# A change to a kernel

A Trainium2 kernel in Tile for eight cores. Each change is traced through the code before it is run; then its result is given, and at the end why.

## The inputs

From the reference program:

~~~python
kernel_name = 'mk_seq_preln_d1_jaxref_r8_c4ad2c'
~~~

The reference program's inputs, by name, type and shape, before any split over the cores:

~~~text
L0_attn_x: bfloat16 [8, 512, 128]
L0_attn_Wq: bfloat16 [128, 16, 64]
L0_attn_bq: bfloat16 [16, 64]
L0_attn_Wk: bfloat16 [128, 16, 64]
L0_attn_bk: bfloat16 [16, 64]
L0_attn_Wv: bfloat16 [128, 16, 64]
L0_attn_bv: bfloat16 [16, 64]
L0_attn_Wo: bfloat16 [16, 64, 128]
L0_attn_bo: bfloat16 [128]
L0_attn_gamma: bfloat16 [128]
L0_attn_beta: bfloat16 [128]
L0_ffn_router_w: bfloat16 [64, 128]
L0_ffn_e_bias: bfloat16 [64]
L0_ffn_Wg: bfloat16 [64, 128, 64]
L0_ffn_Wu: bfloat16 [64, 128, 64]
L0_ffn_Wd: bfloat16 [64, 64, 128]
L0_ffn_SWg: bfloat16 [128, 128]
L0_ffn_SWu: bfloat16 [128, 128]
L0_ffn_SWd: bfloat16 [128, 128]
~~~

## The kernel

This version passes the check below.

~~~python
import concourse.bass as bass
import concourse.tile as tile
from concourse import mybir
BF = mybir.dt.bfloat16
F32 = mybir.dt.float32
FH = mybir.dt.float16
I32 = mybir.dt.int32
ALU = mybir.AluOpType
AF = mybir.ActivationFunctionType
AX = mybir.AxisListType
ET = mybir.EngineType
def input_shard_spec():
    return {"L0_attn_x": (("core_a", "core_b", "hbm"), None, None)}
def kernel(tc, ins, outs):
    nc = tc.nc
    out = outs[0]
    I = {k[3:]: v for k, v in ins.items()}
    with tc.tile_pool(name="const", bufs=1) as const, tc.tile_pool(name="work", bufs=1) as work, \
            tc.tile_pool(name="rot", bufs=2) as rot:
        fin = const.tile([128, 4, 128], BF, name="fin")
        with tc.manual_schedule(engines={ET.PE, ET.Activation, ET.DVE, ET.Pool}):
            body(tc, nc, I, const, work, rot, fin)
        every = const.tile([128, 8, 512], BF, name="every")
        with tc.collective(replica_groups=[list(range(8))], shared_outs=[every[:]], sems=1) as cc:
            (recv,) = cc.sems
            inc = cc.remote_dma_broadcast_einops(every[:], fin[:].rearrange("p t d -> p (t d)"), remote_sem=recv,
                                                 repeat="R p f -> S p R f")
            cc.wait_inc(recv, inc, acquire=[every[:]])
        nc.sync.dma_start(out=out.rearrange("r (p t) d -> p r (t d)", t=4), in_=every[:])
def body(tc, nc, I, const, work, rot, fin):
    V_, S_, P_, T_ = nc.vector, nc.scalar, nc.gpsimd, nc.tensor
    def load(name, shape, src, eng=nc.sync):
        t = const.tile(shape, BF, name=name)
        eng.dma_start(out=t[:], in_=src)
        return t
    xt = load("xt", [128, 4, 128], I["attn_x"].rearrange("b (p t) d -> p (b t) d", t=4))
    wk = load("wk", [128, 1024], I["attn_Wk"].rearrange("d h k -> d (h k)"))
    wq = load("wq", [128, 1024], I["attn_Wq"].rearrange("d h k -> d (h k)"))
    bstk = const.tile([24, 128], BF, name="bstk")
    for n, nm in enumerate(("attn_bq", "attn_bk", "attn_bv")):
        nc.sync.dma_start(out=bstk[8 * n:8 * n + 8, :], in_=I[nm].rearrange("(c h) k -> c (h k)", h=2))
    wv = load("wv", [128, 1024], I["attn_Wv"].rearrange("d h k -> d (h k)"))
    bc = {}
    for nm, n in (("attn_bo", 128), ("attn_beta", 128), ("attn_gamma", 128), ("ffn_e_bias", 64)):
        bc[nm] = load("bc_" + nm, [128, n], I[nm][:].partition_broadcast(128))
    wo = load("wo", [128, 8, 128], I["attn_Wo"].rearrange("(c h) k d -> (h k) c d", h=2))
    rwn = load("rwn", [64, 128], I["ffn_router_w"][:, :])
    sg = load("sg", [128, 128], I["ffn_SWg"][:, :])
    su = load("su", [128, 128], I["ffn_SWu"][:, :])
    sd = load("sd", [128, 128], I["ffn_SWd"][:, :])
    wg = const.tile([128, 64, 64], BF, name="wg")
    wu = const.tile([128, 64, 64], BF, name="wu")
    wd = const.tile([128, 32, 128], BF, name="wd")
    for q in range(4):
        e = slice(16 * q, 16 * q + 16)
        nc.sync.dma_start(out=wg[:, e, :], in_=I["ffn_Wg"][e].rearrange("e h i -> h e i"))
        nc.sync.dma_start(out=wu[:, e, :], in_=I["ffn_Wu"][e].rearrange("e h i -> h e i"))
        nc.sync.dma_start(out=wd[:, 8 * q:8 * q + 8, :], in_=I["ffn_Wd"][e].rearrange("(c e) i h -> (e i) c h", e=2))
    epst = const.tile([128, 2], F32, name="epst")
    V_.memset(epst[:, 0:1], 1e-5)
    V_.memset(epst[:, 1:2], 1e-3)
    zero = const.tile([128, 512], BF, name="zero")
    V_.memset(zero[:], 0.0)
    pre = const.tile([128, 2], F32, name="pre")
    S_.activation(out=pre[:], in_=epst[:], func=AF.Ln)
    S_.activation(out=pre[:], in_=pre[:], func=AF.Exp)
    ident = const.tile([128, 128], BF, name="ident")
    P_.memset(ident[:], 0.0)
    P_.affine_select(out=ident[:], in_=ident[:], compare_op=ALU.not_equal, fill=1.0, base=0,
                     pattern=[[-1, 128]], channel_multiplier=1)
    identh = const.tile([128, 128], FH, name="identh")
    P_.tensor_copy(out=identh[:], in_=ident[:])
    V = [[const.tile([128, 8, 65], FH, name=f"V{s}{n}") for n in range(2)] for s in range(4)]
    for s in range(4):
        for n in range(2):
            P_.memset(V[s][n][:, :, 64:65], 1.0)
    identf = const.tile([128, 128], F32, name="identf")
    P_.tensor_copy(out=identf[:], in_=ident[:])
    def stats(src, nt, nm):
        st = work.tile([128, nt, 6], F32, name="st_" + nm)
        mv = work.tile([128, nt, 2], F32, name="mv_" + nm)
        for t in range(nt):
            V_.bn_stats(out=st[:, t, :], in_=src[:, t, :])
        for t in range(nt):
            V_.bn_aggr(out=mv[:, t, :], in_=st[:, t, :])
        return mv
    def rsqrt_act(mv, nt, ei, nm):
        rs = work.tile([128, nt], F32, name="rs_" + nm)
        S_.activation(out=rs[:], in_=mv[:, :, 1], func=AF.Ln, bias=epst[:, ei:ei + 1])
        S_.activation(out=rs[:], in_=rs[:], func=AF.Exp, scale=-0.5)
        return rs
    def rsqrt_newton(mv, nt, eps, nm):
        v = work.tile([128, nt], F32, name="nv_" + nm)
        a = work.tile([128, nt], F32, name="na_" + nm)
        rs = work.tile([128, nt], F32, name="rs_" + nm)
        V_.tensor_scalar(out=v[:], in0=mv[:, :, 1], scalar1=eps, scalar2=None, op0=ALU.add)
        V_.tensor_scalar(out=a[:].bitcast(I32), in0=v[:].bitcast(I32), scalar1=1, scalar2=None, op0=ALU.logical_shift_right)
        V_.tensor_scalar(out=rs[:].bitcast(I32), in0=a[:].bitcast(I32), scalar1=-1, scalar2=0x5f3759df, op0=ALU.mult, op1=ALU.add)
        for _ in range(3):
            V_.scalar_tensor_tensor(out=a[:], in0=rs[:], scalar=-0.5, in1=rs[:], op0=ALU.mult, op1=ALU.mult)
            V_.tensor_tensor(out=a[:], in0=a[:], in1=v[:], op=ALU.mult)
            V_.scalar_tensor_tensor(out=rs[:], in0=a[:], scalar=1.5, in1=rs[:], op0=ALU.add, op1=ALU.mult)
        return rs
    ps_x_cm = tc.psum_pool(name="ps_x", bufs=1)
    ps_x = ps_x_cm.__enter__()
    ps_a_cm = tc.psum_pool(name="ps_a", bufs=2)
    ps_a = ps_a_cm.__enter__()
    warm = ps_a.tile([128, 2, 512], F32, tag="s")
    for _ in range(11):
        T_.matmul(warm[:, 0, :], lhsT=zero[:, 0:128], rhs=zero[:], start=True, stop=True)
    mv0 = stats(xt, 4, "x")
    rs0 = rsqrt_act(mv0, 4, 0, "x")
    h = const.tile([128, 4, 128], FH, name="h")
    hT = const.tile([128, 512], FH, name="hT")
    ph = ps_x.tile([128, 512], FH, tag="t")
    for t in range(4):
        V_.tensor_scalar(out=h[:, t, :], in0=xt[:, t, :], scalar1=mv0[:, t, 0:1], scalar2=rs0[:, t:t + 1],
                         op0=ALU.subtract, op1=ALU.mult)
        T_.transpose(ph[:, 128 * t:128 * t + 128], h[:, t, :], identh[:])
    bT = const.tile([128, 24], F32, name="bT")
    V_.tensor_copy(out=hT[:, 0:256], in_=ph[:, 0:256])
    V_.tensor_copy(out=hT[:, 256:512], in_=ph[:, 256:512])
    pb = ps_x.tile([128, 512], BF, tag="o")
    T_.transpose(pb[:, 0:24], bstk[:], ident[0:24, 0:24])
    V_.tensor_copy(out=bT[:], in_=pb[:, 0:24])
    rwT = const.tile([128, 64], BF, name="rwT")
    hb = const.tile([128, 4, 128], F32, name="hb")
    for t in range(4):
        P_.tensor_scalar(out=hb[:, t, :], in0=xt[:, t, :], scalar1=mv0[:, t, 0:1], scalar2=rs0[:, t:t + 1],
                         op0=ALU.subtract, op1=ALU.mult)
    P_.tensor_tensor(out=hb[:], in0=hb[:], in1=bc["attn_bo"][:].unsqueeze(1).to_broadcast([128, 4, 128]), op=ALU.add)
    xb = const.tile([128, 4, 128], F32, name="xb")
    P_.tensor_tensor(out=xb[:], in0=xt[:], in1=bc["attn_beta"][:].unsqueeze(1).to_broadcast([128, 4, 128]), op=ALU.add)
    K = [const.tile([128, 512], FH, name=f"K{j}") for j in range(8)]
    Q = {}
    P = {}
    ctx = {}
    ctxT = [[const.tile([128, 256], FH, name=f"ctxT{u}{j}") for j in range(8)] for u in range(2)]
    rden = const.tile([128, 16, 4], F32, name="rden")
    sc = {}
    def kproj(j, on_act=False):
        ps = ps_a.tile([128, 512], F32, tag="p", name="pk")
        T_.matmul(ps[:], lhsT=wk[:, 128 * j:128 * j + 128], rhs=hT[:], start=True, stop=True)
        if on_act:
            S_.activation(out=K[j][:], in_=ps[:], func=AF.Identity, bias=bT[:, 8 + j:9 + j])
        else:
            V_.tensor_scalar(out=K[j][:], in0=ps[:], scalar1=bT[:, 8 + j:9 + j], scalar2=None, op0=ALU.add)
    def qproj(u, j):
        ps = ps_a.tile([128, 512], F32, tag="p", name="pq")
        T_.matmul(ps[:, 0:256], lhsT=wq[:, 128 * j:128 * j + 128], rhs=hT[:, 256 * u:256 * u + 256], start=True, stop=True)
        q = rot.tile([128, 256], FH, tag="Q", bufs=4, name="Q")
        V_.tensor_scalar(out=q[:], in0=ps[:, 0:256], scalar1=bT[:, j:j + 1], scalar2=None, op0=ALU.add)
        Q[u, j] = q
    def vproj(s, n, on_act=False):
        ps = ps_a.tile([128, 512], F32, tag="p", name="pv")
        T_.matmul(ps[:], lhsT=hT[:, 128 * s:128 * s + 128], rhs=wv[:, 512 * n:512 * n + 512], start=True, stop=True)
        o, i = V[s][n][:, :, 0:64], ps[:].rearrange("p (h k) -> p h k", k=64)
        if on_act:
            S_.copy(out=o, in_=i)
        else:
            V_.tensor_copy(out=o, in_=i)
    def scores(m):
        u, j, sp = m // 16, (m % 16) // 2, m % 2
        ps = ps_a.tile([128, 2, 512], F32, tag="s", name="sc")
        for s in range(2):
            for a in range(2):
                T_.matmul(ps[:, a, 256 * s:256 * s + 256],
                          lhsT=K[j][64 * a:64 * a + 64, 128 * (2 * sp + s):128 * (2 * sp + s) + 128],
                          rhs=Q[u, j][64 * a:64 * a + 64, :], start=True, stop=True)
        sc[m] = ps
    def expo(m):
        p = rot.tile([128, 2, 2, 256], BF, tag="P", bufs=7, name="P")
        S_.activation(out=p[:].rearrange("p a s q -> p a (s q)"), in_=sc.pop(m)[:], func=AF.Exp, scale=0.125)
        P[m] = p
    def pv(u, j):
        po = ps_x.tile([128, 2, 2, 65], F32, tag="o", name="po")
        for a in range(2):
            for qt in range(2):
                for s in range(4):
                    T_.matmul(po[:, a, qt, :], lhsT=P[16 * u + 2 * j + s // 2][:, a, s % 2, 128 * qt:128 * qt + 128],
                              rhs=V[s][j // 4][:, (2 * j + a) % 8, :], start=(s == 0), stop=(s == 3))
        r = rden[:, 8 * u + j, :].rearrange("p (a q) -> p a q", a=2)
        V_.reciprocal(out=r, in_=po[:, :, :, 64])
        c = rot.tile([128, 2, 2, 64], FH, tag="ctx", bufs=3, name="ctx")
        V_.tensor_tensor(out=c[:].rearrange("p t a k -> p a t k"), in0=po[:, :, :, 0:64],
                         in1=r.unsqueeze(3).to_broadcast([128, 2, 2, 64]), op=ALU.mult)
        ctx[u, j] = c
    def trc(u, j):
        pt = ps_x.tile([128, 256], FH, tag="t", name="pt")
        for qt in range(2):
            T_.transpose(pt[:, 128 * qt:128 * qt + 128], ctx[u, j][:, qt, :, :].rearrange("p h k -> p (h k)"), identh[:])
        V_.tensor_scalar(out=ctxT[u][j][:], in0=pt[:], scalar1=bT[:, 16 + j:17 + j], scalar2=None, op0=ALU.add)
    pa = {}
    def womm(u, js):
        if u not in pa:
            pa[u] = ps_a.tile([128, 2, 128], F32, tag="p", name="pa")
        for j in js:
            for qt in range(2):
                T_.matmul(pa[u][:, qt, :], lhsT=ctxT[u][j][:, 128 * qt:128 * qt + 128], rhs=wo[:, j, :],
                          start=(j == 0 and qt == 0), stop=(j == 7), skip_group_check=True)
    x1 = [const.tile([128, 2, 128], F32, name=f"x1{u}") for u in range(2)]
    h2T = [const.tile([128, 256], BF, name=f"h2T{u}") for u in range(2)]
    cb = [const.tile([128, 32, 256], BF, name=f"cb{u}") for u in range(2)]
    def chain(u):
        y = work.tile([128, 2, 128], F32, name=f"y{u}")
        h2 = work.tile([128, 2, 128], F32, name=f"h2{u}")
        h2L = work.tile([128, 256], BF, name=f"h2L{u}")
        sig = work.tile([128, 2, 64], F32, name=f"sig{u}")
        sfc = work.tile([128, 2, 64], F32, name=f"sfc{u}")
        st = {}
        TT = V_.tensor_tensor
        tl = lambda nm, *shape: work.tile([128, *shape], F32, name=f"{nm}{u}")
        def rsq(mv, ei, nm):
            return rsqrt_act(mv, 2, ei, nm) if u == 0 else rsqrt_newton(mv, 2, (1e-5, 1e-3)[ei], nm)
        def c1():
            TT(out=y[:], in0=pa[u][:], in1=hb[:, 2 * u:2 * u + 2, :], op=ALU.add)
            st["mv"] = stats(y, 2, f"y{u}")
        def c2():
            st["rs"] = rsq(st["mv"], 1, f"y{u}")
            for t in range(2):
                V_.scalar_tensor_tensor(out=x1[u][:, t, :], in0=y[:, t, :], scalar=st["mv"][:, t, 0:1], in1=bc["attn_gamma"][:],
                                        op0=ALU.subtract, op1=ALU.mult)
        def c3():
            for t in range(2):
                V_.scalar_tensor_tensor(out=x1[u][:, t, :], in0=x1[u][:, t, :], scalar=st["rs"][:, t:t + 1],
                                        in1=xb[:, 2 * u + t, :], op0=ALU.mult, op1=ALU.add)
            st["mv2"] = stats(x1[u], 2, f"z{u}")
        def c4():
            st["rs2"] = rsq(st["mv2"], 0, f"z{u}")
        def c5():
            st["pt"] = ps_x.tile([128, 256], F32, tag="t", name="pt2")
            for t in range(2):
                V_.tensor_scalar(out=h2[:, t, :], in0=x1[u][:, t, :], scalar1=st["mv2"][:, t, 0:1], scalar2=st["rs2"][:, t:t + 1],
                                 op0=ALU.subtract, op1=ALU.mult)
                T_.transpose(st["pt"][:, 128 * t:128 * t + 128], h2[:, t, :], identf[:])
        def c6():
            V_.tensor_copy(out=h2T[u][:], in_=st["pt"][:])
            TT(out=h2L[:], in0=st["pt"][:], in1=h2T[u][:], op=ALU.subtract)
        def c7():
            pl = ps_x.tile([128, 2, 64], F32, tag="t", name="pl")
            for t in range(2):
                T_.matmul(pl[:, t, :], lhsT=h2T[u][:, 128 * t:128 * t + 128], rhs=rwT[:], start=True, stop=False)
                T_.matmul(pl[:, t, :], lhsT=h2L[:, 128 * t:128 * t + 128], rhs=rwT[:], start=False, stop=True)
            if u == 0:
                S_.activation(out=sig[:], in_=pl[:], func=AF.Exp, scale=-1.0)
            else:
                S_.activation(out=sig[:], in_=pl[:], func=AF.Tanh, scale=0.5)
        def c8():
            if u == 0:
                V_.tensor_scalar(out=sig[:], in0=sig[:], scalar1=1.0, scalar2=None, op0=ALU.add)
                V_.reciprocal(out=sig[:], in_=sig[:])
            else:
                V_.tensor_scalar(out=sig[:], in0=sig[:], scalar1=0.5, scalar2=0.5, op0=ALU.mult, op1=ALU.add)
            TT(out=sfc[:], in0=sig[:], in1=bc["ffn_e_bias"][:].unsqueeze(1).to_broadcast([128, 2, 64]), op=ALU.add)
        S = sfc[:].rearrange("p t (g e) -> p (t g) e", e=8)
        hi1, lo1, hi2, m2, l2 = tl("hi1", 16, 4), tl("lo1", 16, 4), tl("hi2", 16, 2), tl("m2", 16, 2), tl("l2", 16, 2)
        hi3, m3, l3 = tl("hi3", 16), tl("m3", 16), tl("l3", 16)
        gs, m8, gr, gm = tl("gs", 2, 12), tl("m8", 2, 8), tl("gr", 2, 12), tl("gm", 2, 8)
        msk, rep, m8b, cu, cs = tl("msk", 2, 64), tl("rep", 2, 64), tl("m8b", 2, 8), tl("cu", 2, 64), tl("cs", 2)
        P_.memset(gs[:, :, 8:12], -1e30)
        def c9():
            TT(out=hi1[:], in0=S[:, :, 0:4], in1=S[:, :, 4:8], op=ALU.max)
            TT(out=lo1[:], in0=S[:, :, 0:4], in1=S[:, :, 4:8], op=ALU.min)
            TT(out=hi2[:], in0=hi1[:, :, 0:2], in1=hi1[:, :, 2:4], op=ALU.max)
            TT(out=m2[:], in0=hi1[:, :, 0:2], in1=hi1[:, :, 2:4], op=ALU.min)
            TT(out=l2[:], in0=lo1[:, :, 0:2], in1=lo1[:, :, 2:4], op=ALU.max)
        def c10():
            TT(out=l2[:], in0=l2[:], in1=m2[:], op=ALU.max)
            TT(out=hi3[:], in0=hi2[:, :, 0], in1=hi2[:, :, 1], op=ALU.max)
            TT(out=m3[:], in0=hi2[:, :, 0], in1=hi2[:, :, 1], op=ALU.min)
            TT(out=l3[:], in0=l2[:, :, 0], in1=l2[:, :, 1], op=ALU.max)
            TT(out=l3[:], in0=l3[:], in1=m3[:], op=ALU.max)
            TT(out=gs[:, :, 0:8], in0=hi3[:].rearrange("p (t g) -> p t g", g=8), in1=l3[:].rearrange("p (t g) -> p t g", g=8), op=ALU.add)
        def c11():
            for t in range(2):
                V_.max(out=m8[:, t, :], in_=gs[:, t, 0:8])
            V_.memset(m8[:, :, 4:8], -1e30)
            for t in range(2):
                V_.match_replace(out=gr[:, t, :], in_to_replace=m8[:, t, :], in_values=gs[:, t, :], imm_value=1e30)
            V_.tensor_scalar(out=gm[:], in0=gr[:, :, 0:8], scalar1=1e30, scalar2=None, op0=ALU.is_equal)
            TT(out=msk[:].rearrange("p t (g e) -> p (t g) e", e=8), in0=S,
               in1=gm[:].rearrange("p t g -> p (t g)").unsqueeze(2).to_broadcast([128, 16, 8]), op=ALU.mult)
        def c12():
            for t in range(2):
                V_.max(out=m8b[:, t, :], in_=msk[:, t, :])
            for t in range(2):
                V_.match_replace(out=rep[:, t, :], in_to_replace=m8b[:, t, :], in_values=msk[:, t, :], imm_value=-1e30)
            V_.scalar_tensor_tensor(out=cu[:], in0=rep[:], scalar=-1e30, in1=sig[:], op0=ALU.is_equal, op1=ALU.mult)
            V_.reduce_sum(out=cs[:], in_=cu[:], axis=AX.X)
        def c13():
            V_.tensor_scalar(out=cs[:], in0=cs[:], scalar1=1e-20, scalar2=0.4, op0=ALU.add, op1=ALU.mult)
            V_.reciprocal(out=cs[:], in_=cs[:])
            coef = work.tile([128, 2, 64], BF, name=f"coef{u}")
            TT(out=coef[:], in0=cu[:], in1=cs[:].unsqueeze(2).to_broadcast([128, 2, 64]), op=ALU.mult)
            st["pc"] = ps_x.tile([64, 256], BF, tag="t", name="pc")
            for t in range(2):
                T_.transpose(st["pc"][:, 128 * t:128 * t + 128], coef[:, t, :], ident[:])
        def c14():
            cT = work.tile([64, 256], BF, name=f"cT{u}")
            V_.tensor_copy(out=cT[:], in_=st["pc"][:])
            dco = nc.dram_tensor(f"dco{u}", [64, 256], BF)
            nc.sync.dma_start(out=dco[:, :], in_=cT[:])
            dv = dco[:, :].rearrange("(c a) t -> a c t", a=2)
            for q in range(2):
                for a in range(2):
                    nc.sync.dma_start(out=cb[u][64 * a:64 * a + 64, 16 * q:16 * q + 16, :],
                                      in_=dv[a, 16 * q:16 * q + 16, :].partition_broadcast(64))
        return [c1, c2, c3, c4, c5, c6, c7, c8, c9, c10, c11, c12, c13, c14]
    def rwt():
        pr = ps_x.tile([128, 64], BF, tag="t", name="prw")
        T_.transpose(pr[:], rwn[:], ident[0:64, 0:64])
        V_.tensor_copy(out=rwT[:], in_=pr[:])
    kproj(0, on_act=True)
    qproj(0, 0)
    scores(0)
    kproj(1)
    qproj(0, 1)
    extra = {m: [] for m in range(34)}
    for m, (s, n) in {0: (0, 0), 1: (1, 0), 5: (0, 1), 6: (1, 1), 7: (2, 1), 8: (3, 1)}.items():
        extra[m].append(lambda s=s, n=n: vproj(s, n))
    extra[0].append(lambda: vproj(2, 0))
    extra[1].append(lambda: vproj(3, 0, on_act=True))
    extra[12].append(rwt)
    extra[19].append(lambda: womm(0, range(8)))
    ch0 = chain(0)
    for n, m in enumerate((20, 21, 22, 22, 23, 24, 25, 26, 27, 28, 29, 30, 31, 31)):
        extra[m].append(ch0[n])
    def jm(m, lag):
        m -= lag
        return (m // 16, (m % 16) // 2) if 0 <= m < 32 and m % 2 == 0 else None
    for m in range(32):
        if m + 1 < 32:
            scores(m + 1)
        expo(m)
        x = jm(m, -4)
        if x:
            if x[0] == 0:
                kproj(x[1])
            qproj(*x)
        x = jm(m, 2)
        if x:
            pv(*x)
        x = jm(m, 3)
        if x:
            trc(*x)
            if x[0] == 1 and x[1] >= 1:
                womm(1, [0, 1] if x[1] == 1 else [x[1]])
        for f in extra[m]:
            f()
    ch1 = chain(1)
    ps_a_box = {}
    def moe_unit(u, c, act_copy, eng, last):
        pm = ps_a_box["p"]
        sh = c < 0
        n = 1 if sh else 2
        pg = pm.tile([128, 512], F32, tag="g", bufs=3, name="pg")
        pu = pm.tile([128, 512], F32, tag="u", bufs=2, name="pu")
        for i in range(n):
            cc = 2 * c + i
            gw = sg[:] if sh else wg[:, 2 * cc:2 * cc + 2, :].rearrange("p e i -> p (e i)")
            T_.matmul(pg[:, 256 * i:256 * i + 256], lhsT=gw, rhs=h2T[u][:], start=True, stop=True)
        for i in range(n):
            cc = 2 * c + i
            uw = su[:] if sh else wu[:, 2 * cc:2 * cc + 2, :].rearrange("p e i -> p (e i)")
            T_.matmul(pu[:, 256 * i:256 * i + 256], lhsT=uw, rhs=h2T[u][:], start=True, stop=True)
        w = 256 * n
        ga = rot.tile([128, 512], BF, tag="ga", bufs=3, name="ga")
        S_.activation(out=ga[:, 0:w], in_=pg[:, 0:w], func=AF.Silu)
        hu = rot.tile([128, 512], BF, tag="hu", bufs=12, name="hu")
        if act_copy:
            uc = rot.tile([128, 512], BF, tag="uc", bufs=3, name="uc")
            S_.copy(out=uc[:, 0:w], in_=pu[:, 0:w])
            V_.tensor_tensor(out=hu[:, 0:w], in0=ga[:, 0:w], in1=uc[:, 0:w], op=ALU.mult)
        else:
            V_.tensor_tensor(out=hu[:, 0:w], in0=ga[:, 0:w], in1=pu[:, 0:w], op=ALU.mult)
        st = {"hm": hu}
        def mul():
            hm = rot.tile([128, 512], BF, tag="hm", bufs=6, name="hm")
            eng.tensor_tensor(out=hm[:], in0=hu[:], in1=cb[u][:, 2 * c:2 * c + 2, :].rearrange("p c t -> p (c t)"), op=ALU.mult)
            st["hm"] = hm
        def down():
            for i in range(n):
                dw = sd[:] if sh else wd[:, 2 * c + i, :]
                for t in range(2):
                    T_.matmul(acc[:, 2 * u + t, :], lhsT=st["hm"][:, 256 * i + 128 * t:256 * i + 128 * t + 128], rhs=dw,
                              start=ps_a_box.pop("first", False), stop=last and i == n - 1, skip_group_check=True)
        return (None if sh else mul), down
    pv(1, 7)
    trc(1, 7)
    womm(1, [7])
    ch1[0]()
    ps_a_cm.__exit__(None, None, None)
    ps_m_cm = tc.psum_pool(name="ps_m", bufs=1)
    ps_a_box["p"] = ps_m_cm.__enter__()
    acc = ps_a_box["p"].tile([128, 4, 128], F32, name="acc")
    ps_a_box["first"] = True
    muls, downs = [], []
    def drain(nm, nd):
        while len(muls) > nm:
            f = muls.pop(0)
            if f:
                f()
        while len(downs) > nd:
            downs.pop(0)()
    def finish(u):
        V_.tensor_tensor(out=fin[:, 2 * u:2 * u + 2, :], in0=acc[:, 2 * u:2 * u + 2, :], in1=x1[u][:], op=ALU.add)
    chq = ch1[1:]
    for c in range(-1, 16):
        f = moe_unit(0, c, True, V_ if c % 4 == 3 else P_, c == 15)
        muls.append(f[0])
        downs.append(f[1])
        drain(1, 4)
        if chq:
            chq.pop(0)()
    while chq:
        chq.pop(0)()
    for c in range(-1, 16):
        f = moe_unit(1, c, c % 2 == 0, V_ if c % 2 or c >= 13 else P_, c == 15)
        muls.append(f[0])
        downs.append(f[1])
        drain(3 if c < 12 else 1, 7 if c < 8 else 4)
        if c == 6:
            finish(0)
    drain(0, 0)
    finish(1)
    ps_m_cm.__exit__(None, None, None)
    ps_x_cm.__exit__(None, None, None)
~~~

## The check

Each version is built for the chip and then run in the instruction-level simulator with its race detector on. The run must end, and the outputs must be finite and agree with the reference within bounds. A version can fail by a data race, a semaphore race, a deadlock, NaN or inf, wrong values, a read of memory that it has not written, or a refusal by the build. The simulator fills memory that was never written with NaN and refuses most reads of bytes that still belong to an earlier tile. Tile gives a tile its slot at its first write; tiles of one tag take their slots in the order in which the code first writes them, while other ready work may be reordered; a deadlock over slots is found when the kernel is built.

## Change 1, to the kernel above

~~~diff
--- before.py
+++ after.py
@@ -62,8 +62,7 @@
     zero = const.tile([128, 512], BF, name="zero")
     V_.memset(zero[:], 0.0)
     pre = const.tile([128, 2], F32, name="pre")
-    S_.activation(out=pre[:], in_=epst[:], func=AF.Ln)
-    S_.activation(out=pre[:], in_=pre[:], func=AF.Exp)
+    S_.activation(out=pre[:], in_=epst[:], func=AF.Sqrt)
     ident = const.tile([128, 128], BF, name="ident")
     P_.memset(ident[:], 0.0)
     P_.affine_select(out=ident[:], in_=ident[:], compare_op=ALU.not_equal, fill=1.0, base=0,
@@ -86,19 +85,20 @@
         return mv
     def rsqrt_act(mv, nt, ei, nm):
         rs = work.tile([128, nt], F32, name="rs_" + nm)
-        S_.activation(out=rs[:], in_=mv[:, :, 1], func=AF.Ln, bias=epst[:, ei:ei + 1])
-        S_.activation(out=rs[:], in_=rs[:], func=AF.Exp, scale=-0.5)
+        S_.activation(out=rs[:], in_=mv[:, :, 1], func=AF.Sqrt, bias=epst[:, ei:ei + 1])
+        S_.activation(out=pre[:], in_=rs[:, 0:2], func=AF.Exp, scale=0.0)
+        V_.reciprocal(out=rs[:], in_=rs[:])
         return rs
     def rsqrt_newton(mv, nt, eps, nm):
-        v = work.tile([128, nt], F32, name="nv_" + nm)
-        a = work.tile([128, nt], F32, name="na_" + nm)
-        rs = work.tile([128, nt], F32, name="rs_" + nm)
+        v, w, a, rs = (work.tile([128, nt], F32, name=f"{k}_{nm}") for k in ("nv", "nw", "na", "rs"))
         V_.tensor_scalar(out=v[:], in0=mv[:, :, 1], scalar1=eps, scalar2=None, op0=ALU.add)
+        V_.tensor_scalar(out=w[:], in0=mv[:, :, 1], scalar1=eps, scalar2=-0.5, op0=ALU.add, op1=ALU.mult)
         V_.tensor_scalar(out=a[:].bitcast(I32), in0=v[:].bitcast(I32), scalar1=1, scalar2=None, op0=ALU.logical_shift_right)
         V_.tensor_scalar(out=rs[:].bitcast(I32), in0=a[:].bitcast(I32), scalar1=-1, scalar2=0x5f3759df, op0=ALU.mult, op1=ALU.add)
         for _ in range(3):
-            V_.scalar_tensor_tensor(out=a[:], in0=rs[:], scalar=-0.5, in1=rs[:], op0=ALU.mult, op1=ALU.mult)
-            V_.tensor_tensor(out=a[:], in0=a[:], in1=v[:], op=ALU.mult)
+            for t in range(nt):
+                V_.scalar_tensor_tensor(out=a[:, t:t + 1], in0=rs[:, t:t + 1], scalar=w[:, t:t + 1], in1=rs[:, t:t + 1],
+                                        op0=ALU.mult, op1=ALU.mult)
             V_.scalar_tensor_tensor(out=rs[:], in0=a[:], scalar=1.5, in1=rs[:], op0=ALU.add, op1=ALU.mult)
         return rs
     ps_x_cm = tc.psum_pool(name="ps_x", bufs=1)
@@ -211,7 +211,7 @@
         TT = V_.tensor_tensor
         tl = lambda nm, *shape: work.tile([128, *shape], F32, name=f"{nm}{u}")
         def rsq(mv, ei, nm):
-            return rsqrt_act(mv, 2, ei, nm) if u == 0 else rsqrt_newton(mv, 2, (1e-5, 1e-3)[ei], nm)
+            return rsqrt_newton(mv, 2, (1e-5, 1e-3)[ei], nm)
         def c1():
             TT(out=y[:], in0=pa[u][:], in1=hb[:, 2 * u:2 * u + 2, :], op=ALU.add)
             st["mv"] = stats(y, 2, f"y{u}")
@@ -241,16 +241,9 @@
             for t in range(2):
                 T_.matmul(pl[:, t, :], lhsT=h2T[u][:, 128 * t:128 * t + 128], rhs=rwT[:], start=True, stop=False)
                 T_.matmul(pl[:, t, :], lhsT=h2L[:, 128 * t:128 * t + 128], rhs=rwT[:], start=False, stop=True)
-            if u == 0:
-                S_.activation(out=sig[:], in_=pl[:], func=AF.Exp, scale=-1.0)
-            else:
-                S_.activation(out=sig[:], in_=pl[:], func=AF.Tanh, scale=0.5)
+            S_.activation(out=sig[:], in_=pl[:], func=AF.Tanh, scale=0.5)
         def c8():
-            if u == 0:
-                V_.tensor_scalar(out=sig[:], in0=sig[:], scalar1=1.0, scalar2=None, op0=ALU.add)
-                V_.reciprocal(out=sig[:], in_=sig[:])
-            else:
-                V_.tensor_scalar(out=sig[:], in0=sig[:], scalar1=0.5, scalar2=0.5, op0=ALU.mult, op1=ALU.add)
+            V_.tensor_scalar(out=sig[:], in0=sig[:], scalar1=0.5, scalar2=0.5, op0=ALU.mult, op1=ALU.add)
             TT(out=sfc[:], in0=sig[:], in1=bc["ffn_e_bias"][:].unsqueeze(1).to_broadcast([128, 2, 64]), op=ALU.add)
         S = sfc[:].rearrange("p t (g e) -> p (t g) e", e=8)
         hi1, lo1, hi2, m2, l2 = tl("hi1", 16, 4), tl("lo1", 16, 4), tl("hi2", 16, 2), tl("m2", 16, 2), tl("l2", 16, 2)
@@ -310,16 +303,23 @@
         pr = ps_x.tile([128, 64], BF, tag="t", name="prw")
         T_.transpose(pr[:], rwn[:], ident[0:64, 0:64])
         V_.tensor_copy(out=rwT[:], in_=pr[:])
+    def fill(n):
+        w = ps_a.tile([128, 512], F32, tag="p", name="fillp")
+        for _ in range(n):
+            T_.matmul(w[:], lhsT=zero[:, 0:128], rhs=zero[:], start=True, stop=True)
     kproj(0, on_act=True)
     qproj(0, 0)
+    vproj(0, 0, on_act=True)
+    fill(1)
     scores(0)
     kproj(1)
     qproj(0, 1)
+    vproj(1, 0, on_act=True)
     extra = {m: [] for m in range(34)}
-    for m, (s, n) in {0: (0, 0), 1: (1, 0), 5: (0, 1), 6: (1, 1), 7: (2, 1), 8: (3, 1)}.items():
-        extra[m].append(lambda s=s, n=n: vproj(s, n))
     extra[0].append(lambda: vproj(2, 0))
-    extra[1].append(lambda: vproj(3, 0, on_act=True))
+    extra[1].append(lambda: vproj(3, 0))
+    for m, s, act in ((2, 0, 0), (4, 1, 0), (6, 2, 1), (8, 3, 1)):
+        extra[m].append(lambda s=s, act=act: vproj(s, 1, on_act=act))
     extra[12].append(rwt)
     extra[19].append(lambda: womm(0, range(8)))
     ch0 = chain(0)
@@ -332,21 +332,23 @@
         if m + 1 < 32:
             scores(m + 1)
         expo(m)
-        x = jm(m, -4)
-        if x:
+        x = jm(m, -3)
+        if x and m > 0:
             if x[0] == 0:
                 kproj(x[1])
             qproj(*x)
-        x = jm(m, 2)
-        if x:
-            pv(*x)
-        x = jm(m, 3)
+        x = jm(m, 4)
         if x:
             trc(*x)
             if x[0] == 1 and x[1] >= 1:
                 womm(1, [0, 1] if x[1] == 1 else [x[1]])
+        x = jm(m, 2)
+        if x:
+            pv(*x)
         for f in extra[m]:
             f()
+    trc(1, 6)
+    womm(1, [6])
     ch1 = chain(1)
     ps_a_box = {}
     def moe_unit(u, c, act_copy, eng, last):
~~~

### Trace

1. Hunks, in order.
- `pre`: one `Sqrt` replaces `Ln` and `Exp`; it touches `pre` and `epst`.
- `rsqrt_act` becomes Sqrt, a dummy `Exp` into `pre`, and a DVE `reciprocal` in place. `rsqrt_newton` gains a tile `w` and per-column updates.
- `rsq` always uses Newton.
- c7 and c8 always use the Tanh form on `pl` and `sig`.
- `fill(n)` is new, on `ps_a` tag "p". V projections move: (0,0) and (1,0) before the loop, the rest at m = 0, 1, 2, 4, 6, 8.
- In the main loop, projection lag goes from -4 to -3, `trc` lag from 3 to 4, and `trc` now stands before `pv`. `trc(1, 6)` and `womm(1, [6])` follow the loop.

2. The new rsqrt_act: is any byte read before it is written? `rs` is `[128, 4]`, since its only remaining call is `rsqrt_act(mv0, 4, 0, "x")`. Sqrt writes all of `rs`; `Exp` reads `rs[:, 0:2]`; `reciprocal` then rewrites `rs`. Tile tracks the read-then-write across ACT and DVE. With `scale=0.0` the dummy Exp yields 1, which is finite. The result is 1/sqrt(var + eps), as before. The Trainium skill's ScalarE page advises exactly a Sqrt and a VectorE reciprocal instead of the listed Rsqrt.

3. Newton: is the arithmetic kept? `w` = (var + eps) * -0.5. In the loop `a` = (rs * w) * rs = -0.5 * v * rs², and `rs` = (a + 1.5) * rs. The old pair gave -0.5 * rs² * v, which agrees up to rounding. `w[:, t:t + 1]` is a `[128, 1]` fp32 per-partition scalar, legal on DVE. `v` is still needed for the bit trick and is written first. For `u == 0`, eps is picked by `(1e-5, 1e-3)[ei]`, matching the columns of `epst`.

4. c7/c8: sigmoid(x) = 0.5 * tanh(x/2) + 0.5, which both new lines compute; `sig` is written whole by ACT from `pl`. Closed.

5. `fill(1)`: `w` takes tag "p", one bank, written by one matmul from `zero` and never read. Its release follows that matmul on PE, so nothing later can hold it. `zero` was memset earlier.

6. V projections against `pv`. `pv(0, 0)` runs at m = 2 and needs V[0..3][0]: (0,0) and (1,0) come before the loop, (2,0) at m = 0, (3,0) at m = 1. `pv(0, 4)` runs at m = 10 and needs V[s][1], written at m = 2, 4, 6, 8. All eight halves are covered.

7. Projections with lag -3. `jm(1, -3)`: 4 gives (0,2). At m = 3 `scores(4)` needs K[2] and Q[0,2], both made at m = 1. Middle: m = 13 gives 16, (1,0), and `scores(16)` is issued at m = 15. Last: m = 27 gives 30, (1,7), and `scores(30)` is issued at m = 29. At m = 0 the value is odd, so `m > 0` changes nothing. Every key exists in time.

8. `trc` with lag 4: `trc(u, j)` runs at m = 16u + 2j + 4. First: m = 4, (0,0), whose ctx came from `pv(0, 0)` at m = 2. `trc(0, 7)` falls at m = 18, before `womm(0, range(8))` at m = 19. Last in the loop: m = 30, (1,5). `trc(1, 6)` follows the loop, then the unchanged `pv(1, 7)`, `trc(1, 7)`, `womm(1, [7])`. All j are accumulated, and `ctx` with three buffers never has more than two pending.

9. Tag "p" with two slots: `pa[0]` is taken at m = 19 and read by c1 at m = 20. `pa[1]` is taken at m = 22 and kept to `ch1[0]()`. The qprojs at m = 23, 25, 27 use the remaining slot one after another. No cycle there.

10. Tag "t" of `ps_x`, `bufs=1`: a single slot, shared by `pt` of `trc`, `prw`, `pt2`, `pl` and `pc`. Can a `trc` now fall between the write and the last read of another such tile? The chain list is unchanged: c5 at m = 23, c6 at m = 24, c7 at m = 25, c13 and c14 both at m = 31. Formerly `trc` ran on odd m (23, 25), so c5 at 23 and c6 at 24 had none between. Now `trc` runs on even m.

11. The trip m = 23, then 24, by hand.
- m = 23, extras: c5 writes `pt2` with `T_.transpose(st["pt"][:, 128 * t:128 * t + 128], h2[:, t, :], identf[:])`. `pt2` owns the one "t" slot.
- m = 24: `jm(24, 4)` is 20, giving (1,2). `trc(1, 2)` comes first: PE transposes into a new `pt`, tag "t", and DVE's `V_.tensor_scalar(out=ctxT[u][j][:], in0=pt[:], ...)` reads it.
- m = 24, extras, after `trc` and `pv(1, 3)`: c6 runs `V_.tensor_copy(out=h2T[u][:], in_=st["pt"][:])` and the subtraction, the last reads of `pt2`.

12. Is there an escape? The transposes of `trc(1, 2)` need the slot, freed only once c6's two DVE instructions finish. Those stand in the code behind the DVE `tensor_scalar` of `trc(1, 2)`, which needs the transposes. `body` is traced inside `tc.manual_schedule(engines={ET.PE, ET.Activation, ET.DVE, ET.Pool})`, which names both PE and DVE, so their order is taken as written; the Trainium skill also describes the VectorE queue as strict FIFO. c6 cannot be moved ahead of that `tensor_scalar`. The cycle is PE transpose, slot release, c6 on DVE, `tensor_scalar` on DVE, PE transpose.

13. Other "t" neighbours: `pl` is written by PE and read by ACT within c7 at m = 25. `prw` is read inside `rwt` at m = 12. `pc` at m = 31 is read by c14 in the same trip, with `trc(1, 6)` after the loop. Only `pt2` straddles a `trc`.

14. Weighing: the arithmetic hunks hold, and projection and transpose indices are complete. The one fault is the cycle over the single "t" slot at m = 24, which depends on no timing, so the build should find it before any simulation. The remaining doubt is whether the scheduler could still place c6 earlier despite the manual order. The forecast is a deadlock.

Verdict before the run: it deadlocks (chance of passing: 5 in 100).

### Result

The version deadlocked.

~~~text
concourse.bass_interp.DeadlockException: Deadlock detected!
Tile pt_922 (needed by I-923, InstMatmult from kernel.py::191) is waiting for a slot of tag 't' of pool 'ps_x' (bufs=1); all of that tag's slots are held by pt2_910.
If the tiles on a line above must be live at the same time, raise bufs= for their tag or give some of them another tag.
Core 0, ins I-924, InstMatmult from kernel.py::191 deadlocked waiting for instruction I-923, InstMatmult from kernel.py::191 to start in instruction I-924
Core 0, ins I-925, InstTensorScalarPtr from kernel.py::192 deadlocked waiting for instruction I-923, InstMatmult from kernel.py::191 to complete in instruction I-925
Core 0, ins I-925, InstTensorScalarPtr from kernel.py::192 deadlocked waiting for instruction I-924, InstMatmult from kernel.py::191 to complete in instruction I-925
Core 0, ins I-926, InstMatmult from kernel.py::199 deadlocked waiting for instruction I-925, InstTensorScalarPtr from kernel.py::192 to complete in instruction I-926
Core 0, ins I-926, InstMatmult from kernel.py::199 deadlocked waiting for instruction I-924, InstMatmult from kernel.py::191 to start in instruction I-926
Core 0, ins I-927, InstMatmult from kernel.py::199 deadlocked waiting for instruction I-925, InstTensorScalarPtr from kernel.py::192 to complete in instruction I-927
Core 0, ins I-927, InstMatmult from kernel.py::199 deadlocked waiting for instruction I-926, InstMatmult from kernel.py::199 to start in instruction I-927
Core 0, ins I-929, InstMatmult from kernel.py::180 deadlocked waiting for instruction I-927, InstMatmult from kernel.py::199 to start in instruction I-929
Core 0, ins I-930, InstMatmult from kernel.py::180 deadlocked waiting for instruction I-929, InstMatmult from kernel.py::180 to start in instruction I-930
Core 0, ins I-931, InstMatmult from kernel.py::180 deadlocked waiting for instruction I-930, InstMatmult from /
~~~

## Trying a fix

Step 11 found it: `pt2_910` is the tile c5 writes at m = 23, and `pt_922` with I-923 is `trc(1, 2)` at m = 24. I-925 is the DVE `tensor_scalar` of step 12, ahead of c6. Moving c6 into trip 23 keeps the new `trc` lag.

~~~diff
--- before.py
+++ after.py
@@ -324,5 +324,5 @@
     extra[19].append(lambda: womm(0, range(8)))
     ch0 = chain(0)
-    for n, m in enumerate((20, 21, 22, 22, 23, 24, 25, 26, 27, 28, 29, 30, 31, 31)):
+    for n, m in enumerate((20, 21, 22, 22, 23, 23, 25, 26, 27, 28, 29, 30, 31, 31)):
         extra[m].append(ch0[n])
     def jm(m, lag):
~~~

With c6 in trip 23, both reads of `pt2` stand on DVE before `trc(1, 2)`, so the slot is free at m = 24. The later `pl` is read within trip 25 and `pc` within trip 31, before the next `trc`. Buffer counts and space are unchanged. The two slots of tag "p" show no cycle either. What remains is a value fault hidden behind the deadlock, in Newton or the Tanh form; both already served `u == 1` in nearly this form. Chance of passing: 92 in 100.

The patched version passed the check.

The run confirms that no cycle is left and that the rest of the change passes with c6 in trip 23; the patched version was not run on a chip. The patch cures the fault and keeps all of the change. It gives up the trip between c5 and c6, in which other work could stand. By the code, moving c5 to trip 24, beside c6 and after `trc(1, 2)`, would also serve; that was not run.

## Why change 1 failed

The deciding rule: the last read of a tile that owns the one slot of its tag must not stand, in the fixed order of an engine, behind an instruction that waits on the slot's next user. It comes from `bufs=1` of `ps_x` and from `manual_schedule`, which names DVE. In the passing kernel `jm(m, 3)` ran `trc` on odd m: (1, 2) at m = 23 before c5, (1, 3) at m = 25 after c6, so none fell between.

On a chip. The build stops while the instructions are being ordered, so no program exists and nothing reaches a chip.

The trace in hindsight. Steps 10 to 12 decided it, and they hold: the new even trips of `trc`, the tile that straddles m = 23 to 24, and the fixed order on DVE.

Step 2 is false in one phrase, "advises exactly a Sqrt and a VectorE reciprocal": the Trainium skill's ScalarE page gives the reciprocal first, then `Sqrt`, while the code does the reverse. It does not bear on the result.

Step 10's list of the tiles that share tag "t" leaves out `ph`, whose last reads, the two copies into `hT`, stand before the loop; the omission changes nothing. Step 14's doubt, whether c6 could be placed earlier despite the manual order, is settled: it was not. Step 12's reading of `manual_schedule` rested on its name and arguments; the deadlock, and the pass of the patched version once c6 was written earlier, support it. No second fault showed.

To carry over. When a change moves a call within a manually ordered loop, list every tile of each single-slot tag it uses and check that no other such tile is written before the move's new place and last read after it, behind an instruction in an engine's fixed order that waits on the moved call's tile.
